# A change to a kernel

A Trainium2 kernel in raw Bass. Each change is traced through the code before it is run; then its result is given, and at the end why.

## The inputs

The reference program's inputs, by name, type and shape:

~~~text
x: float32 [32, 32, 512]
cond_128: float32 [32, 128]
fside_S_0: float32 [32]
L0_cond_weight: float32 [32, 8, 9]
L0_cond_c_weight: float32 [32, 128]
L0_ffn_w_gate: float32 [8, 170, 64]
L0_ffn_w_up: float32 [8, 170, 64]
L0_ffn_w_down: float32 [8, 64, 170]
L1_cond_W0: float32 [128, 128]
L1_cond_b0: float32 [128]
L1_cond_W1: float32 [128, 128]
L1_cond_b1: float32 [128]
L1_cond_W2: float32 [128, 8]
L1_cond_b2: float32 [8]
L1_cond_weight: float32 [8, 32, 32, 1]
L1_cond_bias_k: float32 [8, 32]
L1_ffn_gate_w: float32 [32, 512]
L1_ffn_expert_w: float32 [32, 512, 512]
L1_ffn_expert_b: float32 [32, 512]
~~~

## The kernel

This version passes the check below. Parts that the changes do not touch are left out, as marked.

~~~python
import concourse.bass as bass
from concourse import mybir
from contextlib import ExitStack
F32 = mybir.dt.float32
F32R = mybir.dt.float32r
BF16 = mybir.dt.bfloat16
I32 = mybir.dt.int32
U32 = mybir.dt.uint32
ALU = mybir.AluOpType
ACT = mybir.ActivationFunctionType
AX = mybir.AxisListType
P = 128
NB, CH, D = 32, 32, 512
TOK = NB * CH
NT = TOK // P
NPT = P // CH
R = D // P
TAPS = 9
QW = P + 2
OCT = 8
IN8, HID8, OUT8 = D // OCT, 170, D // OCT
OB = P // OCT
HC = -(-HID8 // OB)
HALF = TOK // 2
TPH = NT // 2
BW = HC * IN8
KC = 8
E = 32
DC = D // P
U = 8
NW = 2 * U
# ... lines 32 to 37 stand in the diff
PADROW = 1 << 20
NA, QUAD, PAIR = 16, P // 4, P // 2
# ... lines 40 to 66 left out
C_ONE = C_THR + CHUNKS
# ... lines 68 to 77 left out
def split(ap, group):
    out, at = [], 0
    for _, w in GROUPS[group]:
# ... lines 81 to 83 left out
def build_adaln_ffn(nc, a):
    ctx = ExitStack()
    with ctx:
# ... lines 87 to 95 left out
        def region(size):
            at = cur[0]
# ... lines 98 to 100 left out
        def put(name, shape, dt, at):
            return nc.alloc_sbuf_tensor_at(name, shape, dt, offset=at)
# ... lines 103 to 110 left out
            def put(self, name, shape, dt):
                n = 4 if dt != BF16 else 2
                for s in shape[1:]:
                    n *= s
                t = put(name, shape, dt, self.at)
                self.at += -(-n // 32) * 32
                assert self.at <= self.end, name
                return t
        MB = R * HC * P * 4
        YB = R * TOK * 4
        r_w = region(EARLY * DC * D * 4)
        r_m = region(2 * MB)
        mg = put("mg", [P, R, HC, P], F32R, r_m)
        mu = put("mu", [P, R, HC, P], F32R, r_m + MB)
        r_y = region(2 * YB)
        y0hi = put("y0hi", [P, R, TOK], F32R, r_y)
        y0lo = put("y0lo", [P, R, TOK], F32R, r_y + YB)
        r_h = region(2 * HC * HALF * 4)
        hhi = put("hhi", [P, HC, HALF], F32R, r_h)
        hlo = put("hlo", [P, HC, HALF], F32R, r_h + HC * HALF * 4)
        md = own("md", [P, HC, D], F32R)
        acc = own("acc", [P, NT, D], F32)
        r_t = region(4 * D * 4)
        stmp = put("stmp", [P, 2, D], F32, r_t)
        htmp = put("htmp", [P, 2, D], F32, r_t + 2 * D * 4)
        combT = put("combT", [P, 2, P], F32, r_t)
        r_yr = region(2 * D * 4)
# ... lines 138 to 154 stand in the diff
        perm, wrep, bkr = split(mix[:], "mix")
        perm = perm.bitcast(BF16).rearrange("p (k o) -> p k o", k=OCT)
# ... lines 157 to 162 stand in the diff
        yg = [ex.put(f"yg{i}", [P, D], F32) for i in range(FIRST)]
        xT = [ex.put(f"xT{i}", [P, DC, P], F32) for i in range(2)]
        res = [ex.put(f"res{i}", [P, D], F32) for i in range(U - 1)]
# ... lines 166 to 169 left out
        before = ex.put("before", [E, XMAX], F32)
# ... lines 171 to 177 left out
        parts = put("parts", [P, NT, 2, D], F32, r_w)
# ... lines 179 to 187 left out
        attx = own("attx", [P, NT, KC], F32)
        aggb = own("aggb", [P, NT], F32)
        small = own("small", [P, 46], F32)
        att, sm, wsc, thr, nthr, sud, gap_th, sidf, mx, keyc, cols = (
            small[:, at:at + w] for at, w in ((0, KC), (8, 4), (12, 3), (15, 3), (18, 3), (21, 1), (22, 2), (24, 2), (26, 8), (34, 1), (35, 8)))
        att, sm, keyc, cols = att[0:NB], sm[0:NB], keyc[0:E], cols[0:E]
# ... lines 194 to 204 left out
        at_rank_row = own("at_rank_row", [P, E], F32)
        at_rank, rank_row = at_rank_row[0:E], at_rank_row[:]
# ... lines 207 to 215 stand in the diff
        XT, RS = bank[0:2], bank[2:4]
        COMBT = (BT, BY)
        def logit_bank(j):
            return DN[0] if j == TPH - 1 else G[0]
        def position_bank(j):
            return DN[0] if j in (TPH - 2, TPH - 1) else (UU[0] if j < TPH else G[0])
        def sem(name):
            return ctx.enter_context(nc.semaphore(name))
# ... lines 224 to 241 stand in the diff
        y_mm, y_done, yt_mm, yt_done, lg_mm = (sem(s) for s in ("y_mm", "y_done", "yt_mm", "yt_done", "lg_mm"))
        y_stored = [sem(f"y_stored{i}") for i in range(2)]
        gap_done, th_done, choice_done, pos_mm, pos_done, slots_done, combt_done, eb_mm, acc2_done = (
            sem(s) for s in ("gap_done", "th_done", "choice_done", "pos_mm", "pos_done", "slots_done", "combt_done", "eb_mm", "acc2_done"))
        recs_out = sem("recs_out")
        combt_mm, amat_done = sem("combt_mm"), sem("amat_done")
        cnt_mm, more_done, incl_mm, before_done, list_mm, todo_done = (
            sem(s) for s in ("cnt_mm", "more_done", "incl_mm", "before_done", "list_mm", "todo_done"))
        recs_in = [sem(f"recs_in{g}") for g in range(len(RECS))]
        hist_mm, rank_done, order_mm, order_done, offset_done = (sem(s) for s in ("hist_mm", "rank_done", "order_mm", "order_done", "offset_done"))
        further_in = [sem(f"further_in{u}") for u in range(XU)]
        yg_in = [sem(f"yg_in{b}") for b in range(U)]
        res_out = [sem(f"res_out{b}") for b in range(U)]
        part_in = [sem(f"part_in{j}") for j in range(NT)]
        pool_steps = sem("pool_steps")
        xt_mm, xt_done, r_mm, res_done = (sem(s) for s in ("xt_mm", "xt_done", "r_mm", "res_done"))
# ... lines 258 to 264 stand in the diff
        ones = cf[:, C_ONE:C_ONE + P]
        def recs_group(t):
# ... lines 267 to 284 stand in the diff
            sp.dma_start(slots.rearrange("(c p e) w -> p c (e w)", p=P, e=E),
                         a["pads"].unsqueeze(1).to_broadcast([P, CHUNKS + 1, 4 * E])).then_inc(pads_in, 16)
            def load_w(r):
                b = buffer(r)
                e = sp.value_load(order[0:1, r:r + 1], min_val=0, max_val=E - 1)
                if r >= NA:
                    sp.wait_ge(w_in[b], 16)
                    sp.wait_ge(r_mm, released(b))
                sp.dma_start(wbuf[b][:], a["w"][bass.ds(e, 1)].rearrange("a p c d -> p (a c) d")).then_inc(w_in[b], 16)
            def load_recs(g):
                t0, t1 = RECS[g - 1] if g else 0, RECS[g]
                for p0, w, r, pos in TILES[t0]:
                    sp.dma_start(recs[p0:p0 + w, t0:t1], slots_v[pos:pos + w, r:r + t1 - t0]).then_inc(recs_in[g], 16)
            def store_y(j):
                sp.wait_ge(y_done, j + 1)
                sp.dma_start(y_tab[P * j:P * (j + 1)], yv[:, j % 2]).then_inc(y_stored[j % 2], 16)
# ... lines 301 to 306 stand in the diff
                        load_w(r)
                    sp.wait_ge(u_mm, 2 * HC)
                    sp.wait_ge(g_mm, 2 * HC)
                    sp.wait_ge(recs_out, 2 * TPH * 16)
# ... lines 311 to 328 left out
            with sp.If(bodies > 0):
                with sp.Fori(1, bodies + 1) as g:
                    for u in range(XU):
# ... lines 332 to 334 left out
                        sp.wait_ge(res_out[u], g * 16 + 16 * (len(range(u, TS, U)) - 1))
                        load_further(r, c, u)
                        sp.wait_ge(r_mm, g * XU + (TS + u - 2 * XU + 1))
                        sp.dma_start(wbuf[u][:], a["w"][bass.ds(e, 1)].rearrange("a p c d -> p (a c) d")).then_inc(w_in[u], 16)
            for b in range(U):
                static = len(range(b, TS, U))
                sp.wait_ge(res_out[b], bodies * 16 + 16 * static if b < XU else 16 * static)
            for j in range(NT):
# ... lines 343 to 348 stand in the diff
                pool.wait_ge(slots_done, j + 1)
                for k in range(2):
                    pool.indirect_dma_start(out=slots, out_offset=bass.IndirectOffsetOnAxis(ap=sid[:, j, k:k + 1], axis=0),
                                            in_=rec[:, j, k], in_offset=None).then_inc(recs_out, 16)
            last_early, last_token, last_row = pool.to_reg(HALF - 1), pool.to_reg(TOK - 1), pool.to_reg(2 * TOK - 1)
            def gather(n, b, slot, first=False):
                pool.sem_inc(pool_steps, 1)
                pool.indirect_dma_start(out=yg[b][:], out_offset=None, in_=y_tab[0:HALF] if first else y_tab,
                                        in_offset=bass.IndirectOffsetOnAxis(ap=recs[:, slot, 0:1].bitcast(U32), axis=0),
                                        bounds_check=last_early if first else last_token, oob_is_err=False).then_inc(yg_in[b], 16)
# ... lines 359 to 398 left out
                        scatter(g * XU + (TS + u - XU), u, TS + u)
        @block.scalar
# ... lines 401 to 446 stand in the diff
                    act.wait_ge(h_done, n - 1)
                nc.scalar.activation(stmp[:, n % 2], G[n % 2][:], ACT.Silu, scale=wsc[:, 0:1]).then_inc(silu_done, 1)
            def hid_hi(n):
                act.wait_ge(h_done, n + 1)
                nc.scalar.activation(hhi[:, n % HC], htmp[:, n % 2], ACT.Copy).then_inc(hhi_done, 1)
            def y_evac(j):
                act.wait_ge(y_mm, j + 1)
                if j == 0:
                    act.wait_ge(y0lo_done, NT)
# ... lines 456 to 459 left out
            def yt_evac(j):
# ... lines 461 to 463 left out
                nc.scalar.activation(yT[:].rearrange("p c t -> p (c t)"), BT[:], ACT.Copy).then_inc(yt_done, 1)
            def combt_evac(half):
                act.wait_ge(combt_mm, half + 1)
                if half == 0:
                    act.wait_ge(hlo_done, 2 * HC)
                nc.scalar.activation(combT[:, half], COMBT[half][:, 0:P], ACT.Copy).then_inc(combt_done, 1)
# ... lines 470 to 484 stand in the diff
                        if c == 1:
                            yt_evac(TPH - 1)
# ... lines 487 to 526 left out
        def _(dve):
            chain = [0]
            def link(*results):
                for ins in results:
# ... lines 531 to 562 stand in the diff
                nc.vector.tensor_tensor(bd[:, t].rearrange("p (b o) -> p b o", b=NPT),
# ... lines 564 to 604 stand in the diff
                if n >= 2:
                    dve.wait_ge(hhi_done, n - 1)
                    dve.wait_ge(hlo_done, n - 1)
                nc.vector.tensor_tensor(htmp[:, n % 2], UU[n % 2][:], stmp[:, n % 2], ALU.mult).then_inc(h_done, 1)
            def hid_lo(n):
                dve.wait_ge(hhi_done, n + 1)
                nc.vector.tensor_tensor(hlo[:, n % HC], htmp[:, n % 2], hhi[:, n % HC].bitcast(F32), ALU.subtract).then_inc(hlo_done, 1)
# ... lines 612 to 671 left out
            for half in range(2):
                for c in range(HC):
                    n = half * HC + c
                    if half == 1:
# ... lines 676 to 687 left out
                        if c == 7:
                            place(1)
# ... lines 690 to 700 stand in the diff
                    if t >= 2:
# ... lines 702 to 758 left out
            link(nc.vector.tensor_scalar(junk[0:1, 0:XMAX // XU], cf[0:1, C_IO:C_IO + XMAX:XU], lst[:, 4 * XMAX:4 * XMAX + 1], 0.0, ALU.is_lt, ALU.add,
                                         accum_out=lg[0:1, 0:1]))
# ... lines 761 to 772 left out
            for j in range(NT):
                dve.wait_ge(part_in[j], 16)
                link(nc.vector.tensor_tensor(acc[:, j], acc[:, j], parts[:, j, 0], ALU.add))
                nc.vector.tensor_tensor(acc[:, j], acc[:, j], parts[:, j, 1], ALU.add).then_inc(sum_done, 1)
# ... lines 777 to 869 stand in the diff
                    pe.wait_ge(y_done, j)
                mm(BY[:], bd[:, j], acc[:, j], start=True, stop=True).then_inc(y_mm, 1)
# ... lines 872 to 898 left out
            def bias(half):
# ... lines 900 to 918 left out
            def across(t, n, b, half_, bank_):
# ... lines 920 to 957 left out
            def down(j):
# ... lines 959 to 970 left out
                for c in range(HC):
# ... lines 972 to 974 left out
                    for part, h in enumerate((hhi, hlo)):
                        v = mm(DN[j % 2][:], h[:, c, P * t:P * (t + 1)], md[:, c], start=(c == 0 and part == 0), stop=(c == HC - 1 and part == 1))
                    if c == HC - 1:
                        v.then_inc(d_mm, 1)
# ... lines 979 to 999 stand in the diff
            positions(NT - 2)
# ... lines 1001 to 1061 left out
def layouts(i):
# ... lines 1063 to 1068 left out
    xp = np.zeros((4, R, per, NB, QW), f)
# ... lines 1070 to 1075 left out
    wc = np.zeros((R, per, 3, 4, R, per), f)
# ... lines 1077 to 1082 left out
    out["wc"] = np.tile(wc.reshape(CH, 3, P), (4, 1, 1))
# ... lines 1084 to 1089 left out
    base = np.zeros((P, 3, BW), f)
# ... lines 1091 to 1101 left out
    o["wrep"] = np.tile(i["L1_cond_weight"][..., 0].transpose(2, 1, 0), (NPT, 1, 1))
    o["bkr"] = np.tile(i["L1_cond_bias_k"].T, (NPT, 1))
    o["gwt"] = i["L1_ffn_gate_w"].T.reshape(DC, P, E).transpose(1, 0, 2)
    out["w"] = i["L1_ffn_expert_w"].reshape(E, D, DC, P).transpose(0, 3, 2, 1)
# ... lines 1106 to 1114 stand in the diff
    for n in range(1, OCT):
        S[0, n, n] = S[n, 0, n] = 1
# ... lines 1117 to 1121 left out
    perm = np.zeros((OCT, OB, OCT, OCT, OB), f)
# ... lines 1123 to 1145 left out
    for group, parts in GROUPS.items():
# ... lines 1147 to 1163 left out
~~~

## The check

Each version is built for the chip and then run in the instruction-level simulator with its race detector on. The run must end, and the outputs must be finite and agree with the reference within bounds. A version can fail by a data race, a semaphore race, a deadlock, NaN or inf, wrong values, a read of memory that it has not written, or a refusal by the build. The simulator fills memory that was never written with NaN and refuses most reads of bytes that still belong to an earlier tile. The race detector takes semaphore waits and drains, with what follows from them, as order. Queue order serves between TensorE's matmuls and transposes, except in the row-tile case below; on another engine it does not order a compute instruction's write after an earlier compute instruction's read, whatever the distance. It also counts as data races, when nothing orders them, two engines on one PSUM bank and 32-partition quadrant, reads included; two matmuls from different row tiles of one tiling mode into one bank and quadrant; and two Pool instructions in which different Q7 cores both read or both write the same 16 partitions, the cores being counted from each operand's start partition. A wait on an engine's compute instruction covers its earlier compute instructions. Most reads of SBUF or PSUM bytes last written under another tensor's name are refused, padding included.

## Change 1, to the kernel above

~~~diff
--- before.py
+++ after.py
@@ -32,6 +32,9 @@
 EARLY, MIDDLE, SOON = 3, 9, 12
 LAG = 5
 XU = 2
+FILLS = 10
+CUT = 6
+FIRST_TILES = (2, 3, 0, 1, 4, 5, 6, 7)
 CHUNKS = TOK // P
 XMAX = 32
 assert 2 * TOK // P + E // 2 <= XMAX
@@ -138,17 +141,18 @@
         yv = put("yv", [P, 2, D], F32, r_yr)
         yT = own("yT", [P, DC, P], F32)
         su = Cursor(r_h, 2 * HC * HALF * 4)
-        xp = su.put("xp", [P, NB, QW], F32)
-        base = su.put("base", [P, 3, BW], F32)
-        wc = su.put("wc", [P, 3, P], F32)
+        xp_first = su.put("xp_first", [P, NB // 2, QW], F32)
         nets = su.put("nets", [P, NETS], F32)
-        cbt = su.put("cbt", [P, NB], F32)
-        sel = su.put("sel", [NB, NT, P], F32)
+        sel = su.put("sel", [NB, P + NT * KC], F32)
+        att_by_tile = su.put("att_by_tile", [NB, NT, KC], F32)
+        att_raw = su.put("att_raw", [NB, KC], F32)
         cond, cwt, w0s, w1s, w2s, b01, rows = split(nets[:], "nets")
         h1, h2 = (su.put(n, [P, NB], F32) for n in ("h1", "h2"))
         asum = su.put("asum", [P, 3], F32)
+        base = put("base", [P, 3, BW], F32, r_h + 2 * HC * HALF * 4 - 3 * BW * 4)
+        assert su.at <= r_h + 2 * HC * HALF * 4 - 3 * BW * 4
         low = put("low", [P, BW], F32, r_t)
-        mag = put("mag", [P, BW], F32, r_t + 2 * D * 4)
+        fill = put("fill", [P, 512], BF16, r_t + 2 * D * 4)
         sw = Cursor(r_w, EARLY * DC * D * 4)
         tern = sw.put("tern", [P, 3, BW], BF16)
         mix = sw.put("mix", [P, MIX], F32)
@@ -157,6 +161,12 @@
         wrep = wrep.rearrange("p (o k) -> p o k", k=KC)
         prod = sw.put("prod", [P, CH, KC], F32)
         aggt = sw.put("aggt", [P, CH], F32)
+        wc = sw.put("wc", [P, 3, P], F32)
+        xp_second = sw.put("xp_second", [P, NB // 2, QW], F32)
+        xps = (xp_first, xp_second)
+        mag = sw.put("mag", [P, BW], F32)
+        low_rest = sw.put("low_rest", [P, BW], F32)
+        cbt = sw.put("cbt", [P, NB], F32)
         convs = put("convs", [P, 2, NPT, P], F32, r_yr)
         ex = Cursor(r_w, EARLY * DC * D * 4 + 2 * MB + 2 * YB)
         wbuf = [ex.put(f"wbuf{b}", [P, DC, D], F32) for b in range(MIDDLE)]
@@ -207,9 +217,12 @@
         below = own("below", [E, E], F32)
         order = own("order", [1, E], I32)
         bank = [ctx.enter_context(nc.psum_tensor(f"bank{i}", [P, 512], F32)) for i in range(8)]
-        CONV = bank[0:2]
-        PG, PU = bank[2:4], bank[5:7]
+        CONV = bank
+        ACROSS = {2: bank[4], 3: bank[7], 0: bank[5], 1: bank[6], 4: bank[4], 5: bank[5], 6: bank[6], 7: bank[7]}
+        PG, PU = bank[5:7], bank[2:4]
         PD = (bank[4], bank[7])
+        NETS_BANK, SCALE_BANK = bank[4], bank[7]
+        SCALES = (SCALE_BANK[:, NB:NB + 1], SCALE_BANK[:, NB + 1:NB + 2], NETS_BANK[:, 0:1])
         G, UU, DN = bank[0:2], bank[2:4], bank[5:7]
         BY, BT = bank[4], bank[7]
         EBB = DN + [BT, BY]
@@ -224,18 +237,21 @@
         wc_in, cf_in, nets_in, mix_in, sel_in, kept_in, eb_in = (
             sem(s) for s in ("wc_in", "cf_in", "nets_in", "mix_in", "sel_in", "kept_in", "eb_in"))
         base_in = [sem(f"base_in{m}") for m in range(3)]
-        XPG = (0, 1, 2, 4, 8)
-        xp_in = [sem(f"xp_in{g}") for g in range(len(XPG) - 1)]
+        xp_in = [sem(f"xp_in{half}") for half in range(2)]
+        perm_in = sem("perm_in")
+        fill_set, cbt_done = sem("fill_set"), sem("cbt_done")
         acc_in = sem("acc_in")
         pads_in = sem("pads_in")
         w_in = [sem(f"w_in{b}") for b in range(NW)]
         dve_chain = sem("dve_chain")
         ctx_mm = sem("ctx_mm")
         h1_mm, h1_done, h2_mm, h2_done = (sem(s) for s in ("h1_mm", "h1_done", "h2_mm", "h2_done"))
-        att_mm, att_max, att_exp, att_done = (sem(s) for s in ("att_mm", "att_max", "att_exp", "att_done"))
+        att_mm, att_out, att_max, att_exp, att_done = (sem(s) for s in ("att_mm", "att_out", "att_max", "att_exp", "att_done"))
         attx_mm, attx_done, mix_done = (sem(s) for s in ("attx_mm", "attx_done", "mix_done"))
-        asum_done, scale_mm, thr_done, tern_done = (sem(s) for s in ("asum_done", "scale_mm", "thr_done", "tern_done"))
-        pg_mm, pg_done, pu_mm, pu_done, pd_mm, pd_done = (sem(s) for s in ("pg_mm", "pg_done", "pu_mm", "pu_done", "pd_mm", "pd_done"))
+        asum_done, scale_mm, thr_done, tern_done, low_done, tern_rest = (
+            sem(s) for s in ("asum_done", "scale_mm", "thr_done", "tern_done", "low_done", "tern_rest"))
+        pg_mm, pg_done, pu_mm, pd_mm = (sem(s) for s in ("pg_mm", "pg_done", "pu_mm", "pd_mm"))
+        pu_even, pu_odd, pu_rest, pd_low, pd_high = (sem(s) for s in ("pu_even", "pu_odd", "pu_rest", "pd_low", "pd_high"))
         conv_mm, convs_done, across_mm, y0hi_done, y0lo_done = (sem(s) for s in ("conv_mm", "convs_done", "across_mm", "y0hi_done", "y0lo_done"))
         g_mm, u_mm, silu_done, h_done, hhi_done, hlo_done = (sem(s) for s in ("g_mm", "u_mm", "silu_done", "h_done", "hhi_done", "hlo_done"))
         d_mm, acc_done = sem("d_mm"), sem("acc_done")
@@ -258,7 +274,12 @@
         sum_done, out_done = sem("sum_done"), sem("out_done")
         def by_token(y0, g):
             return y0[:, :, P * g:P * (g + 1)].rearrange("p r (m o) -> p r m o", o=CH // 4)
-        from_across = BT[:].rearrange("p (m r o) -> p r m o", r=R, o=CH // 4)
+        def from_across(t):
+            return ACROSS[t][:].rearrange("p (m r o) -> p r m o", r=R, o=CH // 4)
+        def chunks(c0, c1):
+            return lambda of: of.rearrange("p (r c o) -> p r c o", r=R, o=OB)[:, :, c0:c1]
+        def in_bank(b, c0, c1):
+            return b[:, 0:R * (c1 - c0) * OB].rearrange("p (r c o) -> p r c o", r=R, o=OB)
         ident = cf[:, C_ID:C_ID + P]
         iota = cf[:, C_IO:C_IO + E]
         bmask = cf[:, C_MK:C_MK + NPT]
@@ -267,18 +288,27 @@
             g = next(i for i, end in enumerate(RECS) if t < end)
             return recs_in[g], 16 * len(TILES[t])
         block = ctx.enter_context(nc.Block())
-        BESIDE_TABLES = {0: ("across", 1), 2: ("across", 2), 3: ("conv", 2), 4: ("across", 3), 6: ("across", 4), 7: ("conv", 3),
-                         8: ("across", 5), 10: ("across", 6), 12: ("across", 7)}
+        MIXED = {4: (0,), 5: (1,), 6: (2, 3), 7: (4,), 9: (5,), 10: (6, 7)}
+        def beside(c):
+            first, second = [], []
+            if c < 4:
+                first += [("gate", 2 * c), ("up", 2 * c)]
+                second += [("gate", 2 * c + 1), ("up", 2 * c + 1)]
+            if 2 <= c < 6:
+                first += [("down", 2 * c - 4)]
+                second += [("down", 2 * c - 3)]
+            return first, second
         @block.sync
         def _(sp):
+            sp.dma_start(base[:, 0], a["base"][:, 0]).then_inc(base_in[0], 16)
+            sp.dma_start(mix[:, 0:OCT * P // 2], a["mix"][:, 0:OCT * P // 2]).then_inc(perm_in, 16)
             sp.dma_start(wc[:], a["wc"]).then_inc(wc_in, 16)
-            for n, (g0, g1) in enumerate(zip(XPG, XPG[1:])):
-                sp.dma_start(xp[:, NPT * g0:NPT * g1], a["xp"][:, NPT * g0:NPT * g1]).then_inc(xp_in[n], 16)
-                if n == 0:
-                    for m in range(3):
-                        sp.dma_start(base[:, m], a["base"][:, m]).then_inc(base_in[m], 16)
-                    sp.dma_start(mix[:], a["mix"]).then_inc(mix_in, 16)
+            sp.dma_start(xp_first[:], a["xp"][:, 0:NB // 2]).then_inc(xp_in[0], 16)
+            for m in range(1, 3):
+                sp.dma_start(base[:, m], a["base"][:, m]).then_inc(base_in[m], 16)
             sp.dma_start(sel[:], a["sel"]).then_inc(sel_in, 16)
+            sp.dma_start(mix[:, OCT * P // 2:], a["mix"][:, OCT * P // 2:]).then_inc(mix_in, 16)
+            sp.dma_start(xp_second[:], a["xp"][:, NB // 2:]).then_inc(xp_in[1], 16)
             sp.dma_start(kept[:], a["kept"]).then_inc(kept_in, 16)
             sp.dma_start(eb[:], a["eb"]).then_inc(eb_in, 16)
             sp.dma_start(acc[:], a["x"].rearrange("(j p) d -> p j d", p=P)).then_inc(acc_in, 16)
@@ -301,6 +331,7 @@
             for j in range(NT):
                 if j == TPH:
                     sp.wait_ge(pd_mm, OCT)
+                    sp.wait_ge(conv_mm, 2)
                     sp.wait_ge(mix_done, NT)
                     sp.wait_ge(order_done, 1)
                     for r in range(EARLY):
@@ -343,6 +374,18 @@
                 sp.dma_start(parts[:, j], r_tab_v[:, j]).then_inc(part_in[j], 16)
         @block.gpsimd
         def _(pool):
+            def quantize_rest(i, m, c0, c1):
+                pool.wait_ge(thr_done, m + 1)
+                if i:
+                    pool.wait_ge(tern_rest, i)
+                of = chunks(c0, c1) if m < 2 else (lambda whole: whole)
+                nc.gpsimd.tensor_scalar(of(low_rest[:]), of(base[:, m]), nthr[:, m:m + 1], None, ALU.is_lt).then_inc(low_done, 1)
+                pool.wait_ge(low_done, i + 1)
+                nc.gpsimd.scalar_tensor_tensor(of(tern[:, m]), of(base[:, m]), thr[:, m:m + 1], of(low_rest[:]), ALU.is_gt, ALU.subtract).then_inc(tern_rest, 1)
+            quantize_rest(0, 0, CUT, HC)
+            quantize_rest(1, 1, 0, CUT)
+            quantize_rest(2, 1, CUT, HC)
+            quantize_rest(3, 2, 0, HC)
             pool.wait_ge(pads_in, 16)
             pool.wait_ge(kept_in, 16)
             def keep_record(j):
@@ -401,46 +444,39 @@
         def _(act):
             act.dma_start(nets[:], a["nets"]).then_inc(nets_in, 16)
             act.dma_start(cf[:], a["cf"]).then_inc(cf_in, 16)
-            for m in range(3):
-                act.wait_ge(base_in[m], 16)
-                if m:
-                    act.wait_ge(asum_done, m)
-                nc.scalar.activation(mag[:], base[:, m], ACT.Abs, accum_out=asum[:, m:m + 1]).then_inc(asum_done, 1)
-            def conv_hi(g):
-                act.wait_ge(across_mm, g + 1)
-                nc.scalar.activation(by_token(y0hi, g), from_across, ACT.Copy).then_inc(y0hi_done, 1)
+            def conv_hi(i):
+                act.wait_ge(across_mm, i + 1)
+                nc.scalar.activation(by_token(y0hi, FIRST_TILES[i]), from_across(FIRST_TILES[i]), ACT.Copy).then_inc(y0hi_done, 1)
             for hm, bcol, h, hd in ((h1_mm, 0, h1, h1_done), (h2_mm, 1, h2, h2_done)):
                 act.wait_ge(hm, 1)
-                nc.scalar.activation(h[:], BY[:, NB * bcol:NB * (bcol + 1)], ACT.Gelu, bias=b01[:, bcol:bcol + 1]).then_inc(hd, 1)
-                if bcol == 0:
-                    conv_hi(0)
+                nc.scalar.activation(h[:], NETS_BANK[:, NB * bcol:NB * (bcol + 1)], ACT.Gelu, bias=b01[:, bcol:bcol + 1]).then_inc(hd, 1)
+            act.wait_ge(att_mm, 1)
+            nc.scalar.activation(att_raw[:], NETS_BANK[0:NB, 64:64 + KC], ACT.Copy).then_inc(att_out, 1)
+            def gate_table(k):
+                act.wait_ge(pg_mm, k + 1)
+                nc.scalar.activation(mg[:, :, 0:CUT, OB * k:OB * (k + 1)], in_bank(PG[k % 2], 0, CUT), ACT.Copy).then_inc(pg_done, 1)
+            def gate_rest(k):
+                act.wait_ge(pg_mm, OCT + k + 1)
+                nc.scalar.activation(mg[:, :, CUT:HC, OB * k:OB * (k + 1)], in_bank(PG[0], CUT, HC), ACT.Copy).then_inc(pg_done, 1)
             def up_table(k):
                 act.wait_ge(pu_mm, k + 1)
-                nc.scalar.activation(mu[:, 2:4, :, OB * k:OB * (k + 1)],
-                                     PU[1][:, 0:BW // 2].rearrange("p (r c o) -> p r c o", r=2, o=OB), ACT.Copy).then_inc(pu_done, 1)
-            def gate_table(k):
-                act.wait_ge(pg_mm, k + 1)
-                for h_ in range(2):
-                    v = nc.scalar.activation(mg[:, 2 * h_:2 * h_ + 2, :, OB * k:OB * (k + 1)],
-                                             PG[h_][:, 0:BW // 2].rearrange("p (r c o) -> p r c o", r=2, o=OB), ACT.Copy)
-                v.then_inc(pg_done, 1)
-            def down_table(k):
+                nc.scalar.activation(mu[:, :, 0:CUT, OB * k:OB * (k + 1)], in_bank(PU[0], 0, CUT), ACT.Copy).then_inc(pu_even, 1)
+            def down_low(k):
                 act.wait_ge(pd_mm, k + 1)
-                for h_, (c0, c1) in enumerate(((0, 6), (6, HC))):
-                    v = nc.scalar.activation(md[:, c0:c1, OUT8 * k:OUT8 * (k + 1)],
-                                             PD[h_][:, 0:(c1 - c0) * OUT8].rearrange("p (c o) -> p c o", o=OUT8), ACT.Copy)
-                v.then_inc(pd_done, 1)
-            for g in range(NT):
-                gate_table(g)
-                if g + 1 < NT:
-                    conv_hi(g + 1)
-                up_table(g)
-                if g == 1:
-                    act.wait_ge(att_max, 1)
-                    nc.scalar.activation(att, BY[0:NB, 64:64 + KC], ACT.Exp, bias=sm[:, 1:2], accum_out=sm[:, 2:3]).then_inc(att_exp, 1)
-                if g == 4:
-                    act.wait_ge(attx_mm, 1)
-                    nc.scalar.activation(attx[:].rearrange("p g k -> p (g k)"), BY[:, P:P + NT * KC], ACT.Copy).then_inc(attx_done, 1)
+                nc.scalar.activation(md[:, 0:CUT, OUT8 * k:OUT8 * (k + 1)],
+                                     PD[0][:, 0:CUT * OUT8].rearrange("p (c o) -> p c o", o=OUT8), ACT.Copy).then_inc(pd_low, 1)
+            for k in range(OCT):
+                gate_table(k)
+            conv_hi(0)
+            up_table(0)
+            conv_hi(1)
+            up_table(2)
+            conv_hi(2)
+            conv_hi(3)
+            up_table(4)
+            up_table(6)
+            act.wait_ge(att_max, 1)
+            nc.scalar.activation(att, att_raw[:], ACT.Exp, bias=sm[:, 1:2], accum_out=sm[:, 2:3]).then_inc(att_exp, 1)
             def silu(n):
                 act.wait_ge(g_mm, n + 1)
                 if n >= 2:
@@ -470,15 +506,26 @@
             def weight_tanh(j):
                 act.wait_ge(gap_done, j + 1)
                 nc.scalar.activation(th, gap, ACT.Tanh, scale=0.5).then_inc(th_done, 1)
-            act.wait_ge(tern_done, 3)
+            act.wait_ge(tern_done, 1)
             for half in range(2):
                 for c in range(HC):
                     n = half * HC + c
-                    if half == 0 and 1 <= c <= OCT:
-                        down_table(c - 1)
-                    silu(n)
                     if c >= 1:
                         hid_hi(n - 1)
+                    silu(n)
+                    if half == 0:
+                        if c == 0:
+                            act.wait_ge(attx_mm, 1)
+                            nc.scalar.activation(attx[:].rearrange("p g k -> p (g k)"), SCALE_BANK[:, 0:NT * KC], ACT.Copy).then_inc(attx_done, 1)
+                        for part in beside(c):
+                            for kind, k in part:
+                                if kind == "gate":
+                                    gate_rest(k)
+                                if kind == "down":
+                                    down_low(k)
+                        if c in (7, 8):
+                            conv_hi(2 * c - 10)
+                            conv_hi(2 * c - 9)
                     if half == 1:
                         if c == 0:
                             y_evac(TPH - 1)
@@ -531,32 +578,43 @@
                     chain[0] += 1
                     ins.then_inc(dve_chain, 1)
                 dve.wait_ge(dve_chain, chain[0])
-            dve.wait_ge(cf_in, 16)
-            dve.wait_ge(ctx_mm, 1)
-            link(nc.vector.tensor_copy(cbt[:], PU[1][:, 0:NB]))
-            def scales(m0, m1):
-                dve.wait_ge(scale_mm, min(m0 + 1, 2))
-                link(nc.vector.tensor_scalar(wsc[:, m0:m1], PU[0][:, m0:m1], 1.0 / (OCT * HID8 * IN8), None, ALU.mult))
+            nc.vector.memset(fill[:], 1.0).then_inc(fill_set, 1)
+            def magnitudes(m):
+                dve.wait_ge(base_in[m], 16)
+                if m:
+                    dve.wait_ge(asum_done, m)
+                nc.vector.tensor_scalar(mag[:], base[:, m], 0.0, 0.0, ALU.abs_max, ALU.add, accum_out=asum[:, m:m + 1]).then_inc(asum_done, 1)
+            def scales(m):
+                dve.wait_ge(scale_mm, m + 1)
+                link(nc.vector.tensor_scalar(wsc[:, m:m + 1], SCALES[m], 1.0 / (OCT * HID8 * IN8), None, ALU.mult))
+                link(nc.vector.tensor_scalar(thr[:, m:m + 1], wsc[:, m:m + 1], 0.5, None, ALU.mult),
+                     nc.vector.tensor_scalar(nthr[:, m:m + 1], wsc[:, m:m + 1], -0.5, None, ALU.mult))
                 nc.vector.engine_nop().then_inc(thr_done, 1)
-                link(nc.vector.tensor_scalar(thr[:, m0:m1], wsc[:, m0:m1], 0.5, None, ALU.mult),
-                     nc.vector.tensor_scalar(nthr[:, m0:m1], wsc[:, m0:m1], -0.5, None, ALU.mult))
-            def quantize(m):
-                link(nc.vector.tensor_scalar(low[:], base[:, m], nthr[:, m:m + 1], None, ALU.is_lt))
-                nc.vector.scalar_tensor_tensor(tern[:, m], base[:, m], thr[:, m:m + 1], low[:], ALU.is_gt, ALU.subtract).then_inc(tern_done, 1)
-                dve.wait_ge(tern_done, m + 1)
-            def conv_evac(g):
-                dve.wait_ge(conv_mm, g // 2 + 1)
-                if g >= 2:
-                    dve.wait_ge(across_mm, g - 1)
-                nc.vector.tensor_tensor(convs[:, g % 2], CONV[g % 2][:].rearrange("p (n q) -> p n q", n=NPT),
+            def quantize_first():
+                of = chunks(0, CUT)
+                link(nc.vector.tensor_scalar(of(low[:]), of(base[:, 0]), nthr[:, 0:1], None, ALU.is_lt))
+                nc.vector.scalar_tensor_tensor(of(tern[:, 0]), of(base[:, 0]), thr[:, 0:1], of(low[:]), ALU.is_gt, ALU.subtract).then_inc(tern_done, 1)
+            def conv_evac(i):
+                g = FIRST_TILES[i]
+                dve.wait_ge(conv_mm, g // TPH + 1)
+                if i >= 2:
+                    dve.wait_ge(across_mm, i - 1)
+                nc.vector.tensor_tensor(convs[:, i % 2], CONV[g][:].rearrange("p (n q) -> p n q", n=NPT),
                                         cbt[:, NPT * g:NPT * (g + 1)].unsqueeze(2).to_broadcast([P, NPT, P]), ALU.add).then_inc(convs_done, 1)
-            def conv_lo(g):
-                dve.wait_ge(y0hi_done, g + 1)
-                nc.vector.tensor_tensor(by_token(y0lo, g), from_across, by_token(y0hi, g).bitcast(F32), ALU.subtract).then_inc(y0lo_done, 1)
+            def conv_lo(i):
+                g = FIRST_TILES[i]
+                dve.wait_ge(y0hi_done, i + 1)
+                nc.vector.tensor_tensor(by_token(y0lo, g), from_across(g), by_token(y0hi, g).bitcast(F32), ALU.subtract).then_inc(y0lo_done, 1)
             def up_table(k):
                 dve.wait_ge(pu_mm, k + 1)
-                nc.vector.tensor_copy(mu[:, 0:2, :, OB * k:OB * (k + 1)],
-                                      PU[0][:, 0:BW // 2].rearrange("p (r c o) -> p r c o", r=2, o=OB)).then_inc(pu_done, 1)
+                nc.vector.tensor_copy(mu[:, :, 0:CUT, OB * k:OB * (k + 1)], in_bank(PU[1], 0, CUT)).then_inc(pu_odd, 1)
+            def up_rest(k):
+                dve.wait_ge(pu_mm, OCT + k + 1)
+                nc.vector.tensor_copy(mu[:, :, CUT:HC, OB * k:OB * (k + 1)], in_bank(PG[1], CUT, HC)).then_inc(pu_rest, 1)
+            def down_high(k):
+                dve.wait_ge(pd_mm, k + 1)
+                nc.vector.tensor_copy(md[:, CUT:HC, OUT8 * k:OUT8 * (k + 1)],
+                                      PD[1][:, 0:(HC - CUT) * OUT8].rearrange("p (c o) -> p c o", o=OUT8)).then_inc(pd_high, 1)
             def mixed_kernel(t):
                 link(nc.vector.tensor_tensor(prod[:], wrep, attx[:, t].unsqueeze(1).to_broadcast([P, CH, KC]), ALU.mult))
                 link(nc.vector.tensor_reduce(aggt[:], prod[:], AX.X, ALU.add))
@@ -564,41 +622,34 @@
                                         aggt[:].unsqueeze(1).to_broadcast([P, NPT, CH]),
                                         bmask.unsqueeze(2).to_broadcast([P, NPT, CH]), ALU.mult).then_inc(mix_done, 1)
                 dve.wait_ge(mix_done, t + 1)
-            scales(0, 1)
-            quantize(0)
-            conv_evac(0)
-            conv_evac(1)
-            scales(1, 3)
+            magnitudes(0)
+            scales(0)
+            quantize_first()
+            dve.wait_ge(ctx_mm, 1)
+            nc.vector.tensor_copy(cbt[:], SCALE_BANK[:, 0:NB]).then_inc(cbt_done, 1)
+            dve.wait_ge(cbt_done, 1)
+            magnitudes(1)
+            scales(1)
+            for i in range(TPH):
+                conv_evac(i)
+            for k in range(1, OCT, 2):
+                up_table(k)
+            for i in range(TPH):
+                conv_lo(i)
+            dve.wait_ge(att_out, 1)
+            link(nc.vector.reduce_max(sm[:, 0:1], att_raw[:], axis=AX.X))
+            nc.vector.tensor_scalar(sm[:, 1:2], sm[:, 0:1], -1.0, None, ALU.mult).then_inc(att_max, 1)
+            magnitudes(2)
+            dve.wait_ge(att_exp, 1)
+            dve.wait_ge(sel_in, 16)
+            link(nc.vector.reciprocal(sm[:, 3:4], sm[:, 2:3]))
+            link(nc.vector.tensor_scalar(att, att, sm[:, 3:4], None, ALU.mult))
+            nc.vector.tensor_tensor(att_by_tile[:], att.unsqueeze(1).to_broadcast([NB, NT, KC]),
+                                    sel[:, P:].rearrange("n (t k) -> n t k", k=KC), ALU.mult).then_inc(att_done, 1)
+            scales(2)
             nc.vector.tensor_tensor(sud, wsc[:, 1:2], wsc[:, 2:3], ALU.mult).then_inc(dve_chain, 1)
             chain[0] += 1
-            quantize(1)
-            conv_evac(2)
-            conv_lo(0)
-            for g in range(NT):
-                if g in (2, 4):
-                    conv_evac(g + 2)
-                up_table(g)
-                if g == 0:
-                    conv_evac(3)
-                if g + 1 < NT:
-                    conv_lo(g + 1)
-                if g == 0:
-                    quantize(2)
-                if g in (2, 4):
-                    conv_evac(g + 3)
-                if g == 1:
-                    dve.wait_ge(att_mm, 1)
-                    link(nc.vector.reduce_max(sm[:, 0:1], BY[0:NB, 64:64 + KC], axis=AX.X))
-                    nc.vector.tensor_scalar(sm[:, 1:2], sm[:, 0:1], -1.0, None, ALU.mult).then_inc(att_max, 1)
-                if g == 2:
-                    dve.wait_ge(att_exp, 1)
-                    link(nc.vector.reciprocal(sm[:, 3:4], sm[:, 2:3]))
-                    nc.vector.tensor_scalar(att, att, sm[:, 3:4], None, ALU.mult).then_inc(att_done, 1)
-                if g == NT - 1:
-                    dve.wait_ge(attx_done, 1)
-                    dve.wait_ge(mix_in, 16)
-                    link(nc.vector.tensor_tensor(prod[:, 0:NT, :], attx[:], bkr.unsqueeze(1).to_broadcast([P, NT, KC]), ALU.mult))
-                    link(nc.vector.tensor_reduce(aggb[:], prod[:, 0:NT, :], AX.X, ALU.add))
+            dve.wait_ge(cf_in, 16)
             def hidden(n):
                 dve.wait_ge(silu_done, n + 1)
                 dve.wait_ge(u_mm, n + 1)
@@ -690,11 +741,40 @@
                             place(2)
                         if c == 8:
                             place(3)
-                    hidden(n)
-                    if c >= 1:
-                        hid_lo(n - 1)
-                    if half == 0 and 1 <= c <= NT:
-                        mixed_kernel(c - 1)
+                    if half == 0:
+                        first, second = beside(c)
+                        if c == 1:
+                            dve.wait_ge(attx_done, 1)
+                            dve.wait_ge(mix_in, 16)
+                            link(nc.vector.tensor_tensor(prod[:, 0:NT, :], attx[:], bkr.unsqueeze(1).to_broadcast([P, NT, KC]), ALU.mult))
+                            link(nc.vector.tensor_reduce(aggb[:], prod[:, 0:NT, :], AX.X, ALU.add))
+                        if c in (7, 8):
+                            conv_evac(2 * c - 10)
+                            conv_evac(2 * c - 9)
+                        if c == 7:
+                            dve.wait_ge(tern_rest, 4)
+                        if c >= 1:
+                            hid_lo(n - 1)
+                        for kind, k in first:
+                            if kind == "up":
+                                up_rest(k)
+                            if kind == "down":
+                                down_high(k)
+                        hidden(n)
+                        for kind, k in second:
+                            if kind == "up":
+                                up_rest(k)
+                            if kind == "down":
+                                down_high(k)
+                        if c in (8, 9):
+                            conv_lo(2 * c - 12)
+                            conv_lo(2 * c - 11)
+                        for t in MIXED.get(c, ()):
+                            mixed_kernel(t)
+                    else:
+                        hidden(n)
+                        if c >= 1:
+                            hid_lo(n - 1)
                 hid_lo(half * HC + HC - 1)
                 for t in range(TPH):
                     j = half * TPH + t
@@ -777,93 +857,146 @@
         @block.tensor
         def _(pe):
             mm = nc.tensor.matmul
-            def conv(i, shifts):
-                if 0 in shifts:
-                    if 2 * i in XPG:
-                        pe.wait_ge(xp_in[XPG.index(2 * i)], 16)
-                    if i == 0:
-                        pe.wait_ge(xp_in[XPG.index(1)], 16)
-                    if i >= 1:
-                        pe.wait_ge(convs_done, 2 * i)
+            def conv(half, shifts):
                 for s in shifts:
                     for g in range(4):
-                        for t in (2 * i, 2 * i + 1):
+                        for t in range(TPH):
                             at = CH * ((g + t) % 4)
-                            v = mm(CONV[t % 2][CH * g:CH * (g + 1)].rearrange("p (n q) -> p n q", n=NPT), wc[at:at + CH, s, CH * g:CH * (g + 1)],
-                                   xp[at:at + CH, NPT * t:NPT * (t + 1), s:s + P], start=(s == 0), stop=(s == 2))
+                            v = mm(CONV[TPH * half + t][CH * g:CH * (g + 1)].rearrange("p (n q) -> p n q", n=NPT),
+                                   wc[at:at + CH, s, CH * g:CH * (g + 1)], xps[half][at:at + CH, NPT * t:NPT * (t + 1), s:s + P],
+                                   start=(s == 0), stop=(s == 2))
                 if 2 in shifts:
                     v.then_inc(conv_mm, 1)
-            def across_conv(g):
-                pe.wait_ge(convs_done, g + 1)
-                if g >= 1:
-                    pe.wait_ge(y0lo_done, g)
+            def across_conv(i):
+                pe.wait_ge(convs_done, i + 1)
                 for b in range(NPT):
-                    v = nc.tensor.transpose(BT[:, P * b:P * (b + 1)], convs[:, g % 2, b], ident)
+                    v = nc.tensor.transpose(ACROSS[FIRST_TILES[i]][:, P * b:P * (b + 1)], convs[:, i % 2, b], ident)
                 v.then_inc(across_mm, 1)
-            def table(k, m, banks, made, used):
+            def scale(m):
+                pe.wait_ge(asum_done, m + 1)
+                if m == 1:
+                    pe.wait_ge(cbt_done, 1)
+                mm(SCALES[m], ones, asum[:, m:m + 1], start=True, stop=True).then_inc(scale_mm, 1)
+            def gate_table(k):
+                if k == 0:
+                    pe.wait_ge(tern_done, 1)
+                    pe.wait_ge(perm_in, 16)
+                if k >= 2:
+                    pe.wait_ge(pg_done, k - 1)
+                mm(in_bank(PG[k % 2], 0, CUT), perm[:, k], chunks(0, CUT)(tern[:, 0]), start=True, stop=True).then_inc(pg_mm, 1)
+            def up_table(k):
+                if k == 0:
+                    pe.wait_ge(tern_rest, 2)
+                if k >= 2:
+                    pe.wait_ge((pu_even, pu_odd)[k % 2], k // 2)
+                mm(in_bank(PU[k % 2], 0, CUT), perm[:, k], chunks(0, CUT)(tern[:, 1]), start=True, stop=True).then_inc(pu_mm, 1)
+            def gate_rest(k):
                 if k >= 1:
-                    pe.wait_ge(used, 2 * k if m == 1 else k)
-                cut = BW // 2 if m < 2 else 6 * OUT8
-                for h_, (c0, c1) in enumerate(((0, cut), (cut, BW))):
-                    v = mm(banks[h_][:, 0:c1 - c0], perm[:, k], tern[:, m, c0:c1], start=True, stop=True)
-                v.then_inc(made, 1)
-            pe.wait_ge(wc_in, 16)
-            def scale(m0, m1):
-                pe.wait_ge(asum_done, m1)
-                mm(PU[0][:, m0:m1], ones, asum[:, m0:m1], start=True, stop=True).then_inc(scale_mm, 1)
-            conv(0, (0,))
+                    pe.wait_ge(pg_done, OCT + k)
+                mm(in_bank(PG[0], CUT, HC), perm[:, k], chunks(CUT, HC)(tern[:, 0]), start=True, stop=True).then_inc(pg_mm, 1)
+            def up_rest(k):
+                if k == 0:
+                    pe.wait_ge(tern_rest, 3)
+                else:
+                    pe.wait_ge(pu_rest, k)
+                mm(in_bank(PG[1], CUT, HC), perm[:, k], chunks(CUT, HC)(tern[:, 1]), start=True, stop=True).then_inc(pu_mm, 1)
+            def down_table(k):
+                if k == 0:
+                    pe.wait_ge(attx_done, 1)
+                    pe.wait_ge(tern_rest, 4)
+                else:
+                    pe.wait_ge(pd_low, k)
+                    pe.wait_ge(pd_high, k)
+                for bank_, c0, c1 in ((PD[0], 0, CUT), (PD[1], CUT, HC)):
+                    v = mm(bank_[:, 0:(c1 - c0) * OUT8], perm[:, k], tern[:, 2, c0 * OUT8:c1 * OUT8], start=True, stop=True)
+                v.then_inc(pd_mm, 1)
+            pe.wait_ge(fill_set, 1)
+            for _ in range(FILLS):
+                mm(bank[0][:], fill[:, 0:P], fill[:], start=True, stop=True)
             pe.wait_ge(nets_in, 16)
             pe.wait_ge(cf_in, 16)
-            mm(PU[1][:, 0:NB], cwt, cond, start=True, stop=False)
-            mm(PU[1][:, 0:NB], rows[0:1, 0:P], ones[0:1, 0:NB], start=False, stop=True).then_inc(ctx_mm, 1)
-            mm(BY[:, 0:NB], w0s, cond, start=True, stop=True).then_inc(h1_mm, 1)
+            mm(SCALE_BANK[:, 0:NB], cwt, cond, start=True, stop=False)
+            mm(SCALE_BANK[:, 0:NB], rows[0:1, 0:P], ones[0:1, 0:NB], start=False, stop=True).then_inc(ctx_mm, 1)
+            mm(NETS_BANK[:, 0:NB], w0s, cond, start=True, stop=True).then_inc(h1_mm, 1)
+            scale(0)
+            pe.wait_ge(h1_done, 1)
+            mm(NETS_BANK[:, NB:2 * NB], w1s, h1[:], start=True, stop=True).then_inc(h2_mm, 1)
+            pe.wait_ge(h2_done, 1)
+            mm(NETS_BANK[0:NB, 64:64 + KC], h2[:], w2s, start=True, stop=False)
+            mm(NETS_BANK[0:NB, 64:64 + KC], ones[0:1, 0:NB], rows[0:1, P:P + KC], start=False, stop=True).then_inc(att_mm, 1)
+            gate_table(0)
+            gate_table(1)
+            pe.wait_ge(wc_in, 16)
+            pe.wait_ge(xp_in[0], 16)
+            conv(0, (0,))
+            gate_table(2)
             conv(0, (1,))
-            scale(0, 1)
+            gate_table(3)
             conv(0, (2,))
-            pe.wait_ge(thr_done, 1)
-            scale(1, 3)
-            pe.wait_ge(h1_done, 1)
-            mm(BY[:, NB:2 * NB], w1s, h1[:], start=True, stop=True).then_inc(h2_mm, 1)
+            scale(1)
+            for k in range(4, OCT):
+                gate_table(k)
+            pe.wait_ge(att_out, 1)
             across_conv(0)
-            conv(1, range(3))
-            pe.wait_ge(mix_in, 16)
-            for g in range(OCT):
-                for m, banks, made, used in ((0, PG, pg_mm, pg_done), (1, PU, pu_mm, pu_done)):
-                    if g == 0:
-                        pe.wait_ge(tern_done, m + 1)
-                    table(g, m, banks, made, used)
-                    kind, t = BESIDE_TABLES.get(2 * g + m, (None, 0))
-                    if kind == "across":
-                        across_conv(t)
-                    elif kind == "conv":
-                        conv(t, range(3))
-                if g == 0:
-                    pe.wait_ge(h2_done, 1)
-                    mm(BY[0:NB, 64:64 + KC], h2[:], w2s, start=True, stop=False)
-                    mm(BY[0:NB, 64:64 + KC], ones[0:1, 0:NB], rows[0:1, P:P + KC], start=False, stop=True).then_inc(att_mm, 1)
-                if g == 3:
-                    pe.wait_ge(sel_in, 16)
-                    pe.wait_ge(att_done, 1)
-                    for t in range(NT):
-                        v = mm(BY[:, P + KC * t:P + KC * (t + 1)], sel[:, t], att, start=True, stop=True)
-                    v.then_inc(attx_mm, 1)
+            pe.wait_ge(thr_done, 2)
+            across_conv(1)
             pe.wait_ge(pg_done, OCT)
-            pe.wait_ge(pu_done, 2 * OCT)
+            across_conv(2)
+            up_table(0)
+            up_table(1)
+            across_conv(3)
+            up_table(2)
+            up_table(3)
+            def products(bank_, tab, n, half, parts):
+                for r in range(R):
+                    for part in parts:
+                        v = mm(bank_[:], tab[:, r, n % HC], (y0hi, y0lo)[part][:, r, HALF * half:HALF * (half + 1)],
+                               start=(r == 0 and part == 0), stop=(r == R - 1 and part == 1))
+                return v
+            def tables_beside(part):
+                for kind, k in part:
+                    if kind == "gate":
+                        gate_rest(k)
+                    if kind == "up":
+                        up_rest(k)
+                    if kind == "down":
+                        down_table(k)
+            def first_chunks():
+                pe.wait_ge(convs_done, TPH)
+                pe.wait_ge(y0hi_done, TPH)
+                products(G[0], mg, 0, 0, (0,))
+                up_table(4)
+                up_table(5)
+                products(G[1], mg, 1, 0, (0,))
+                up_table(6)
+                up_table(7)
+                pe.wait_ge(pu_even, OCT // 2)
+                pe.wait_ge(pu_odd, OCT // 2)
+                products(UU[0], mu, 0, 0, (0,))
+                products(UU[1], mu, 1, 0, (0,))
+                pe.wait_ge(y0lo_done, TPH)
+                for n in range(2):
+                    first, second = beside(n)
+                    products(G[n], mg, n, 0, (1,)).then_inc(g_mm, 1)
+                    if n == 0:
+                        scale(2)
+                        pe.wait_ge(att_done, 1)
+                        mm(SCALE_BANK[:, 0:NT * KC], sel[:, 0:P], att_by_tile[:].rearrange("n t k -> n (t k)"), start=True, stop=True).then_inc(attx_mm, 1)
+                    tables_beside(first)
+                    products(UU[n], mu, n, 0, (1,)).then_inc(u_mm, 1)
+                    tables_beside(second)
             def hidden(n, half):
-                c = n % HC
-                if n < 2:
-                    pe.wait_ge(convs_done, NT - 1 + n)
-                if n % HC == 0:
-                    pe.wait_ge(y0hi_done, (half + 1) * TPH)
-                    pe.wait_ge(y0lo_done, (half + 1) * TPH)
-                for banks, tab, used, made in ((G, mg, silu_done, g_mm), (UU, mu, h_done, u_mm)):
-                    if n >= 2:
-                        pe.wait_ge(used, n - 1)
-                    for r in range(R):
-                        for part, y in enumerate((y0hi, y0lo)):
-                            v = mm(banks[n % 2][:], tab[:, r, c], y[:, r, HALF * half:HALF * (half + 1)],
-                                   start=(r == 0 and part == 0), stop=(r == R - 1 and part == 1))
-                    v.then_inc(made, 1)
+                first, second = beside(n) if half == 0 else ((), ())
+                if n == HC:
+                    pe.wait_ge(y0hi_done, NT)
+                    pe.wait_ge(y0lo_done, NT)
+                if n == CUT:
+                    pe.wait_ge(pg_done, 2 * OCT)
+                    pe.wait_ge(pu_rest, OCT)
+                for banks, tab, used, made, part in ((G, mg, silu_done, g_mm, first), (UU, mu, h_done, u_mm, second)):
+                    pe.wait_ge(used, n - 1)
+                    products(banks[n % 2], tab, n, half, (0, 1)).then_inc(made, 1)
+                    tables_beside(part)
             def y(j):
                 pe.wait_ge(acc_done, j + 1)
                 if j >= 1:
@@ -979,21 +1112,23 @@
                     if c in steps:
                         step, tile = steps[c]
                         step(tile)
+            first_chunks()
             for half in range(2):
-                for c in range(HC):
+                for c in range(0 if half else 2, HC):
                     if half == 1 and c == 1:
                         pe.wait_ge(amat_done, TPH - 1)
                     hidden(half * HC + c, half)
-                    if half == 0 and c < OCT:
-                        if c == 0:
-                            pe.wait_ge(attx_done, 1)
-                            pe.wait_ge(y0lo_done, NT)
-                            pe.wait_ge(tern_done, 3)
-                        table(c, 2, PD, pd_mm, pd_done)
+                    if half == 0 and c == 6:
+                        pe.wait_ge(pd_low, OCT)
+                        pe.wait_ge(pd_high, OCT)
+                        pe.wait_ge(xp_in[1], 16)
+                        conv(1, range(3))
+                    if half == 0 and c in (7, 8):
+                        across_conv(2 * c - 10)
+                        across_conv(2 * c - 9)
                     if half == 1 and c in beside_hidden:
                         for step, tile in beside_hidden[c]:
                             step(tile)
-                pe.wait_ge(pd_done, OCT)
                 for t in range(TPH):
                     down(half * TPH + t)
             product(0, 0, 1)
@@ -1106,9 +1241,10 @@
     out["eb"] = np.tile(i["L1_ffn_expert_b"], (TPH, 1))
     def bf16_bits(v):
         return (np.ascontiguousarray(v).view(np.uint32) >> 16).astype(np.uint16).reshape(P, -1).view(f)
-    sel = np.zeros((NB, NT, P), f)
+    sel = np.zeros((NB, P + NT * KC), f)
     for b in range(NB):
-        sel[b, b // NPT, b % NPT * CH:(b % NPT + 1) * CH] = 1
+        sel[b, b % NPT * CH:(b % NPT + 1) * CH] = 1
+        sel[b, P + b // NPT * KC:P + (b // NPT + 1) * KC] = 1
     out["sel"] = sel
     S = np.zeros((OCT, OCT, OCT), f)
     S[0, 0, 0] = 1
~~~

### Trace

1. The diff, in order.
- New constants: FILLS, CUT=6, FIRST_TILES.
- SBUF: xp split into xp_first (r_h) and xp_second (r_w). base sits at the end of r_h; fill replaces mag in r_t; wc, mag, low_rest and cbt are in r_w.
- PSUM: CONV is banks 0-7, PG 5/6, PU 2/3, PD 4/7. NETS is bank 4, SCALE is bank 7, and ACROSS maps tiles 2,3,0,1,4,5,6,7 to banks 4,7,5,6,4,5,6,7.
- Semaphores: perm_in, fill_set, cbt_done, att_out, low_done and tern_rest are new; pu_even/odd/rest and pd_low/high replace pu_done and pd_done.
- SP: new load order, plus `sp.wait_ge(conv_mm, 2)`.
- Pool: four quantize_rest calls.
- ACT and DVE: magnitudes move to DVE, evacuations are split, and tiles 4-7 move into hidden chunks 7-9.
- PE: fills, first_chunks, and conv(1) after chunk 6; `pe.wait_ge(pd_done, OCT)` before down is removed.
- Host: sel gains a tile mask.

2. Space in r_w: 3*4*512*4 = 24576 bytes. tern is 4224, mix (512+256+8 words) 3104, prod 1024, aggt 128, wc 1536, xp_second 8320, mag 2816, low_rest 2816, cbt 128: 24096 in all. It fits by 480, taking the mix widths from its views.

3. Does base collide with h? r_h is 45056 bytes and base starts at 36608, which is 14080 into hlo, inside chunk 6. hid_lo(6) runs at DVE c=7, after `dve.wait_ge(tern_rest, 4)`, Pool's last base read. The rest of su ends near 12 KB, in hhi chunks 0-5. Those readers finish before attx_mm, which ACT waits for at c=0. Closed.

4. Reuse of r_t and r_w. low lies under stmp, and silu(0) follows `act.wait_ge(tern_done, 1)`. fill lies under htmp, and the first htmp write waits for u_mm 1, later than the fills on PE. The weight loads over r_w wait for pd_mm 8, conv_mm 2 and mix_done 8. cbt is last read by conv_evac(7) at c=8, and mixed_kernel(7) is at c=10, so mix_done 8 covers it.

5. Pool operands: base, tern, low_rest, thr and nthr are all SBUF, so the bar on Pool access to PSUM is not met. Its second instruction waits for low_done i+1, and each reuse of low_rest waits for tern_rest i. thr_done is raised by a nop after link has waited, so thr and nthr are complete.

6. Banks 4 and 7 early. h2 waits h1_done, att waits h2_done, and across_conv(0) waits att_out. scale(1) waits cbt_done, and across_conv(1) waits thr_done 2, which follows the DVE read of SCALES[1]. scale(2) follows `pe.wait_ge(y0lo_done, TPH)`. down_table(0) waits attx_done and tern_rest 4, the latter implying scales(2) has read bank 4. Closed.

7. Banks 2, 3, 5 and 6 early. across_conv(2) waits convs_done 3, so tiles 2, 3 and 0 are out before up_table(0) and (1) write banks 2 and 3. pg_done 8 precedes across into banks 5 and 6. up_table(2) waits pu_even 1, up_table(3) pu_odd 1, up_table(7) pu_odd 3. gate_rest(0) in bank 5 and up_rest(0) in bank 6 follow y0lo_done 4. All closed.

8. Can the start deadlock? ACT does conv_hi(0), up 0, conv_hi(1), up 2, conv_hi(2), conv_hi(3), up 4, up 6. PE issues across 0,1,2, up 0,1, across 3, up 2,3, then G[0] high with y0hi_done 4, then up 4,5, G[1] high, up 6,7. DVE drains up 1,3,5,7 before conv_lo. Neither needs y0lo. att_done needs att_exp, which follows ACT's up 6. No cycle.

9. Hidden chunks. At c=0, up_rest(1) waits pu_rest 1, which DVE gives before hidden(0). At c=2, down_table(1) waits pd_low 1 and pd_high 1, both from the first part. The last table calls are at c=5. conv(1) at c=6 follows pg_done 16, pu_rest 8, pd_low 8 and pd_high 8, so banks 4-7 are free. conv_evac(4) and (5) precede DVE hidden(7), and across_conv(4) and (5) follow PE hidden(7); no cycle.

10. Values: sel gives out[m, t, k] = att[4t + m//32, k], the old result. gate and up use (r c o), down uses (c o), each with 704 columns. abs_max against 0 then add gives the sum of magnitudes.

11. Who frees bank 5 before half 0's down? ACROSS[5] is bank 5. DVE reads it last in conv_lo(5), run at c=8 by `conv_lo(2 * c - 11)`, which stands after `hidden(n)`. The DVE order is therefore hidden(8) raising h_done to 9, conv_lo(4), conv_lo(5), hid_lo(8), hidden(9) raising h_done to 10. down(0) writes DN[0], also bank 5.

12. What does PE wait for in between? across_conv(6) and (7) wait for convs_done 7 and 8, raised before hidden(8). hidden(9) needs silu_done 8 and h_done 8; hidden(10) needs silu_done 9 and h_done 9. The value 9 comes from DVE's hidden(8), one instruction short of conv_lo(4). silu_done 9 does cover ACT's conv_hi(5) from c=7, but not the DVE read. PE's `pe.wait_ge(y0lo_done, NT)` stands only at n == HC, after down(0) to down(3). The old code waited for y0lo_done NT at c=0; that wait went with the removed block.

13. Does down itself close it? Its waits, in the lines around `for c in range(HC)`, are left out. A wait inside that loop matched to chunk c would ask little at c=0, while the first matmul with `start=(c == 0 and part == 0)` already writes bank 5. A wait for the last hlo before chunk 0 would close it. No printed line orders it. Bank 6 (conv_lo(6) at c=9) is safer, since down(1) follows all chunks of down(0). BY and BT are safe, because y(j) waits acc_done j+1, later on DVE.

14. The Trainium skill's PSUM page says a TensorE write and a VectorE read on one bank and quadrant collide and must be guarded by semaphore, whatever the address. Distance in time is no order for the detector.

15. Forecast: layout, values and progress look sound. The one access no printed wait closes is down(0)'s first write to bank 5 against DVE's conv_lo(5), a PSUM race. The unprinted waits in down leave real room for a pass.

Verdict before the run: it fails with a data race (chance of passing: 42 in 100).

### Result

The version was refused by the build.

~~~text
ValueError: I-859: Engine Pool is invalid for TensorScalarPtr instruction. Must be DVE. A scalar_tensor_tensor runs only on the Vector engine (DVE), and the compiler refuses the program. Use nc.vector.scalar_tensor_tensor
  line 1297, in kernel: build_adaln_ffn(nc, a)
  line 375, in build_adaln_ffn: @block.gpsimd
  line 385, in _: quantize_rest(0, 0, CUT, HC)
  line 384, in quantize_rest: nc.gpsimd.scalar_tensor_tensor(of(tern[:, m]), of(base[:, m]), thr[:, m:m + 1], of(low_rest[:]), ALU.is_gt, ALU.subtract).then_inc(tern_rest, 1)
~~~

## Trying a fix

The build stops at file line 384: the second instruction of `quantize_rest` is `nc.gpsimd.scalar_tensor_tensor`, which runs only on DVE. The change set this off by giving Pool the remaining ternary chunks; the call at line 385 is merely the first of four. Step 5 checked operands and waits, never the opcode. This repair computes (base > thr) - (base < nthr) on Pool with allowed instructions. Another [P, BW] F32 scratch takes 2816 bytes against 480 free in r_w, so the comparison goes into `tern` and `tensor_tensor` subtracts `low_rest` in place, after a wait for both comparisons. `quantize_first` uses DVE and stays. Separately, steps 11 to 13 likely name a second fault: no printed wait puts `conv_lo(5)` before `down(0)` on bank 5. The removed `y0lo_done` wait returns, for half 0, before `down`.

~~~diff
--- before.py
+++ after.py
@@ -381,6 +381,7 @@
                 of = chunks(c0, c1) if m < 2 else (lambda whole: whole)
                 nc.gpsimd.tensor_scalar(of(low_rest[:]), of(base[:, m]), nthr[:, m:m + 1], None, ALU.is_lt).then_inc(low_done, 1)
-                pool.wait_ge(low_done, i + 1)
-                nc.gpsimd.scalar_tensor_tensor(of(tern[:, m]), of(base[:, m]), thr[:, m:m + 1], of(low_rest[:]), ALU.is_gt, ALU.subtract).then_inc(tern_rest, 1)
+                nc.gpsimd.tensor_scalar(of(tern[:, m]), of(base[:, m]), thr[:, m:m + 1], None, ALU.is_gt).then_inc(low_done, 1)
+                pool.wait_ge(low_done, 2 * (i + 1))
+                nc.gpsimd.tensor_tensor(of(tern[:, m]), of(tern[:, m]), of(low_rest[:]), ALU.subtract).then_inc(tern_rest, 1)
             quantize_rest(0, 0, CUT, HC)
             quantize_rest(1, 1, 0, CUT)
@@ -1130,4 +1131,6 @@
                         for step, tile in beside_hidden[c]:
                             step(tile)
+                if half == 0:
+                    pe.wait_ge(y0lo_done, NT)
                 for t in range(TPH):
                     down(half * TPH + t)
~~~

Both comparisons yield 0 or 1, exact in BF16, and `low_done` reaches 2, 4, 6, 8 before each subtraction, so the values match and `tern_rest` keeps its four counts. All operands start at partition 0. The `y0lo_done` wait cannot deadlock: `conv_lo(7)` needs `across_conv(7)` and `conv_hi(7)`, issued before `down`, and nothing ahead of it on DVE needs `down`. The risks are a Pool refusal of the mixed BF16 and F32 subtraction, and faults in the large reordering that the refusal hid. Chance of passing: 70 in 100.

The patched version was refused by the build.

~~~text
DOES NOT COMPILE: (TensorScalarPtr: I-1563)Source Kernel "kernel:"File "kernel.py",line 587 [INTERNAL_ERROR] [NCC_IXCG864] ISA check failed
 6# 0x00005609CB98859B in bin/walrus_driver
[cut]
~~~

### A second try, on top of the first

The first fault is gone: Pool's opcode is no longer refused, and one that it hid now shows. The message, cut at its end, gives line 587 and a failed ISA check on TensorScalarPtr. The hunk starting at file line 578 puts the instruction of `magnitudes` at 586; the first patch added one line above, so it is 587. That instruction, new in this change, fuses `ALU.abs_max`, `ALU.add` and `accum_out`. The untouched `junk` instruction uses `ALU.is_lt`, `ALU.add` and `accum_out` and passed, so `abs_max`, alone or with the accumulator, is the likely refused part. Step 10 checked only its arithmetic. A repair needs the same sum on DVE without `abs_max`: max(x, -x), then `tensor_reduce` as in `mixed_kernel`. This keeps magnitudes off ACT, as the change intended, and covers all three calls.

~~~diff
--- before.py
+++ after.py
@@ -585,5 +585,7 @@
                 if m:
                     dve.wait_ge(asum_done, m)
-                nc.vector.tensor_scalar(mag[:], base[:, m], 0.0, 0.0, ALU.abs_max, ALU.add, accum_out=asum[:, m:m + 1]).then_inc(asum_done, 1)
+                link(nc.vector.tensor_scalar(mag[:], base[:, m], -1.0, None, ALU.mult))
+                link(nc.vector.tensor_tensor(mag[:], mag[:], base[:, m], ALU.max))
+                nc.vector.tensor_reduce(asum[:, m:m + 1], mag[:], AX.X, ALU.add).then_inc(asum_done, 1)
             def scales(m):
                 dve.wait_ge(scale_mm, m + 1)
~~~

The three instructions use ordinary operations, and each `link` waits before `mag` is read or rewritten. `asum_done` still rises once per call, after the reduction, and guards the next reuse of `mag`; no space is added. The sum may round differently, which moves a ternary value only at a near tie. The main risk is another hidden refusal or race, since the simulator has not yet run the reordered kernel; Pool's mixed-type subtraction is also still unproven. Chance of passing: 66 in 100.

The patched version passed the check.

The pass confirms that the build takes Pool's in-place mixed-type subtraction and DVE's `ALU.max` route; the patched version was not run on a chip. It cures both refusals. It gives up the fused magnitude sum for three DVE instructions, and the overlap of `down(0)` with late `conv_lo` reads. That `y0lo_done` wait rests on a guess at left-out lines of `down`, and no run tested it alone; whether `abs_max` fails alone was not tested either.

## Why change 1 failed

Two operation choices decide the case. The rule that `scalar_tensor_tensor` runs only on the Vector engine comes from the message; operands, semaphores and order play no part in it. Before the change, `quantize` issued that operation as `nc.vector.scalar_tensor_tensor`, on the legal engine.

The second refusal concerns an instruction form on DVE itself. The runs bear out that the fused absolute sum in `magnitudes` cannot be encoded as written: replacing that one instruction was the whole second patch, and the build then passed. They do not separate `ALU.abs_max` itself from its pairing with `accum_out`. Before the change ACT took these sums with `ACT.Abs` and `accum_out`, a form that the build accepted.

On a chip. The build refuses this version, so no program exists and nothing reaches a chip.

The trace in hindsight. Step 5 went wrong. It listed "base, tern, low_rest, thr and nthr are all SBUF", checked only the bar on PSUM and the semaphores, and took for granted that Pool accepts the instruction. Step 10 did the same on DVE: "abs_max against 0 then add gives the sum of magnitudes" is right as arithmetic but says nothing of whether the instruction can be encoded. Both operations were new on their engine in the diff, and each was a question to settle.

The race that steps 11 to 15 forecast was never reached: no run simulated that order. The order they give is correct for the printed lines. Step 15 is wrong to call bank 5 the one access that no printed wait closes. By the printed waits bank 6 is open too: `conv_hi(6)` on ACT follows `silu(8)` and `conv_lo(6)` on DVE follows `hidden(9)`, while PE's `hidden(10)` asks only for `silu_done` 9 and `h_done` 9, so no printed wait orders either read before `down(1)` writes that bank. Step 13 calls it safer because `down(1)` follows all chunks of `down(0)`; that holds if `down(0)` waits for the last hidden chunk, and such a wait would stand in lines left out. Whether either was a race stays unclear. The patched version has neither: its `pe.wait_ge(y0lo_done, NT)` before half 0's `down` loop covers both banks, and `conv_lo` itself waits for `y0hi_done`, so ACT's reads are covered too. The byte sums in steps 2 and 3 recount correctly.

To carry over. When a change moves work to another engine, check that the target engine accepts each operation, fused form and accumulator included, before tracing operands and semaphores: Pool refuses `scalar_tensor_tensor`, and the fused `abs_max` sum that replaced ACT's was refused on DVE.
